# A change to a kernel

A Trainium2 kernel in raw Bass. Each change is traced through the code before it is run; then its result is given, and at the end why.

## The inputs

From the reference program:

~~~python
kernel_name = 'mk_adaln_attn_ffn_d1_seqx_r4_091a1c'
~~~

The reference program's inputs, by name, type and shape:

~~~text
x: float32 [32, 64, 1024]
itok_B_8_3872: int32 [32]
itok_B_0_15: int32 [32]
L0_cond_log_dt: float32 [64]
L0_cond_C: float32 [64, 64, 2]
L0_cond_log_A_real: float32 [64, 64]
L0_cond_A_imag: float32 [64, 64]
L0_cond_D: float32 [64]
L0_attn_Wq: float32 [1024, 1024]
L0_attn_Wk: float32 [256, 1024]
L0_attn_Wv: float32 [256, 1024]
L0_attn_Wo: float32 [1024, 1024]
L0_cond2_weights: float32 [16, 64, 64]
L0_ffn_W_base: float32 [1024, 1024]
L0_ffn_gate_W: float32 [8, 1024]
L0_ffn_A: float32 [8, 8, 1024]
L0_ffn_B: float32 [8, 1024, 8]
~~~

## The kernel

This version passes the check below. Parts that the changes do not touch are left out, as marked.

~~~python
from contextlib import ExitStack
import concourse.bass as bass
import numpy as np
from concourse import mybir
F32 = mybir.dt.float32
F32R = mybir.dt.float32r
I32 = mybir.dt.int32
U32 = mybir.dt.uint32
ALU = mybir.AluOpType
ACT = mybir.ActivationFunctionType
AX_X = mybir.AxisListType.X
P = 128
NB, S, L = 32, 64, 1024
TOK = NB * S
NJ = L // P
NMODE = 64
HD, NKV, REP = 32, 8, 4
NG = NKV // 4
NQT = NG * REP
NPAIR = NB // 2
NE, RANK = 8, 8
NPROJ = NE + NE * RANK
NBASE = NPROJ + L
HALF_OUT = L // 2
BLK = HALF_OUT
# ... lines 26 to 30 left out
HALF = P // 2
GP = HGRP // 2
KROW = P - 1 + L
# ... lines 34 to 80 left out
def build(nc, x_conv, x_nat, lens, cond, modes, d_skip,
          w_qk, w_v, w_o, w_cond, w_ffn, w_b, consts, out):
    ctx = ExitStack()
    with ctx:
# ... lines 85 to 95 left out
        x1_dram = nc.dram_tensor("x1_scratch", [TOK, L], F32, kind="Internal").ap()
        ps = ctx.enter_context(nc.psum_tensor("ps", [P, 8, 512], F32))
# ... lines 98 to 108 left out
        TR = 3
        toep = sb("toep", [P, TR, L + HALF], F32, s1)
# ... lines 111 to 135 left out
        VR = 4
# ... lines 137 to 162 left out
        xr = [block_at(f"xr_{n}", 18 + 4 * n, [P, L]) for n in range(3)]
# ... lines 164 to 174 left out
        def unit_tiles(name, table, dt):
            ends = [table[u // 2][u % 2 * 2:u % 2 * 2 + 2] for u in range(14)]
            return [block_at(f"{name}_{u}", b0, [P, b1 - b0 + 1, BLK], dt) for u, (b0, b1) in enumerate(ends)]
# ... lines 178 to 182 left out
        def wb(part, idx, t):
            tile = wb_tiles[part][2 * idx + t // 2]
            return tile[:, t % 2 * (tile.shape[1] - 1), :]
# ... lines 186 to 190 left out
        x1 = [block_at(f"x1_{n}", at, [P, L]) for n, at in enumerate((54, 58, 22, 26))]
# ... lines 192 to 197 left out
        bexp_hi = block_at("bexp_hi", 52, [2 * NH, L], F32R)
        bexp_lo = block_at("bexp_lo", 60, [2 * NH, L], F32R)
        bexp_raw = block_at("bexp_raw", 50, [2 * NH, L])
# ... lines 201 to 217 left out
        st_x1, st_last = signals("st_x1", 3), signal("st_last")
# ... lines 219 to 250 left out
        pe_p, pe_x, v_sum_out, v_wts = [signal(n) for n in ("pe_p", "pe_x", "v_sum_out", "v_wts")]
        v_causal = signal("v_causal")
        def bank(n):
            return ps[:, n, :]
        PASSES = ((0, 0), (0, 1), (1, 0))
# ... lines 256 to 260 left out
        def load_parameters(sp):
            for half in (slice(0, NMODE), slice(NMODE, P)):
# ... lines 263 to 286 left out
        def step_heads(step):
            return slice(step * GP, (step + 1) * GP) if step < 2 else slice((step - 1) * HGRP, step * HGRP)
        def step_cols(step):
            return slice(step * P, (step + 1) * P) if step < 2 else slice(0, GC)
# ... lines 291 to 305 left out
        def exponents(gp, g):
# ... lines 307 to 309 left out
            hs = slice(g * HGRP, (g + 1) * HGRP)
            for i, r in enumerate(("rho32", "rho")):
# ... lines 312 to 330 left out
        def first_factors(gp):
            gp.wait_ge(a_set, 6)
            gp.tensor_tensor(M("den"), M("den"), M("aim2"), ALU.add).then_inc(g_den, 1)
# ... lines 334 to 337 left out
            gp.tensor_tensor(M("em"), M("em"), M("tanh"), ALU.add)
            link(gp, gp.tensor_tensor(M("u"), M("u"), M("ua"), ALU.add))
            gp.tensor_tensor(M("tanh"), M("e1"), M("e1"), ALU.add)
# ... lines 341 to 353 left out
        def phase_rates(v):
# ... lines 355 to 358 left out
            chain(v, v.tensor_scalar(M("k"), M("th"), 1.0 / TWO_PI, ROUND, ALU.mult, ALU.add))
            chain(v, v.tensor_scalar(M("k"), M("k"), ROUND, None, ALU.subtract))
            chain(v, v.scalar_tensor_tensor(M("t0"), M("k"), -PI_A, M("th"), ALU.mult, ALU.add))
            chain(v, v.scalar_tensor_tensor(M("t1"), M("k"), -PI_B, M("t0"), ALU.mult, ALU.add))
            chain(v, v.scalar_tensor_tensor(M("r"), M("k"), -PI_C, M("t1"), ALU.mult, ALU.add))
            chain(v, v.tensor_scalar(M("vr"), M("r"), 1.0 / TWO_PI, None, ALU.mult))
            chain(v, v.tensor_scalar(M("t0"), M("vr"), float(HB), ROUND, ALU.mult, ALU.add))
# ... lines 366 to 368 left out
        def phase_turns(v, step):
            part = step_cols(step)
            for i, r in enumerate(("v32", "vr")):
# ... lines 372 to 374 left out
            for i, half in enumerate((0, 0, 1)):
                v.tensor_scalar(rn[:, i, part], ph[:, half, part], C("off")[:, i:i + 1], ROUND, ALU.add, ALU.add).then_inc(v_ph, 1)
        def phase_fractions(v, step):
            part = step_cols(step)
            v.wait_ge(v_ph, 5 * step + 5)
            for i, half in enumerate((0, 0, 1)):
# ... lines 381 to 385 left out
        def first_tables(v):
# ... lines 387 to 398 left out
            v.tensor_tensor(M("cr"), M("t0"), M("t1"), ALU.add)
            chain(v, v.tensor_tensor(M("ci"), M("th"), M("k"), ALU.subtract))
        def tables(v, step):
            part, hs = step_cols(step), step_heads(step)
            for i, c in enumerate(("cr", "ci")):
# ... lines 404 to 414 left out
        def first_kernels_pe(pe, half):
            pe.wait_ge(v_tab, half + 1)
            pe.wait_ge(g_rtab, half + 1)
            cols = step_cols(half)
            pe.matmul(ps[:, 6, cols], ltab[:, cols], rtab[:, cols], start=True, stop=True).then_inc(pe_k, 1)
        def first_kernels_out(v, half):
# ... lines 421 to 425 left out
            v.tensor_tensor(k0, k0, along(d_at[:, 0, half:half + 1], GP), ALU.add).then_inc(v_k, 1)
        def store_first_kernels(eng, half):
            eng.wait_ge(v_k, half + 1)
            heads = kpad.ap()[half * GP:(half + 1) * GP, P - 1:P - 1 + L].rearrange("k (a b) -> k a b", b=HB)
# ... lines 430 to 433 left out
        def kernels_pe(pe, g):
            pe.wait_ge(v_tab, 2 * (g + 1))
            pe.wait_ge(v_ke, step_of(g))
            for u in range(2):
                cols = slice(u * P, (u + 1) * P)
                for r in range(2):
                    rows = slice(r * HALF, (r + 1) * HALF)
                    mm = pe.matmul(ps[:, 6 + r, cols], ltab[rows, cols], rtab[rows, cols], start=True, stop=True)
            mm.then_inc(pe_k, 1)
        def stored_before(g):
            return 16 * 2 * ((g + 1) // 2)
        def kernels_out(v, g):
# ... lines 446 to 457 left out
            v.tensor_tensor(k, k, high, ALU.add).then_inc(v_ke, 1)
            v.wait_ge(v_ke, step_of(g) + 1)
            k0 = k.rearrange("p u (i b) -> p u i b", b=HB)[:, :, :, 0]
            v.tensor_tensor(k0, k0, along(d_at[:, g, :], GP), ALU.add).then_inc(v_k, 1)
        def store_kernels(eng, g):
            eng.wait_ge(v_k, step_of(g) + 1)
            heads = kpad.ap()[g * HGRP:(g + 1) * HGRP, P - 1:P - 1 + L].rearrange("(u k) (a b) -> k a u b", u=2, b=HB)
# ... lines 465 to 483 left out
        FIRST_ROWS = [(0, 2 * P + HALF), (2 * P + HALF, NJ // 2 * P + HALF), (NJ // 2 * P + HALF, L + HALF)]
        ROW_HALVES = [(0, (L + HALF) // 2), ((L + HALF) // 2, L + HALF)]
# ... lines 486 to 504 left out
        W_COLS = NJ * P // W_PIECES
        def conv_loads(sp):
# ... lines 507 to 510 left out
            for n in range(1, S // 2):
# ... lines 512 to 519 left out
                if 0 <= part < 3:
                    cols = slice(piece * W_COLS, (piece + 1) * W_COLS)
                    source = w_v[:, part * NJ * P:(part + 1) * NJ * P] if part < 2 else w_qk[0]
                    sp.dma_start(wraw[:, part, cols], source[:, cols]).then_inc(ld_w[part // 2 * 2], 16)
        def wide(pe, n, c, d, start, stop=False):
            at = d * P + (1 - c) * HALF
            for r in range(2):
                rows = slice(r * HALF, (r + 1) * HALF)
                mm = pe.matmul(ps[:, 2 * (n % 3) + r, d * NB:NJ * NB], toep[rows, n % TR, at:at + P],
                               xc[rows, n // XH % XR, 1 - c, n % XH, 0:(NJ - d) * NB],
                               start=start, stop=stop)
            return mm
        def narrow(pe, n, c, d, start, stop=False):
            for half in range(2):
                at = d * P + (1 + half - c) * HALF
                for r in range(2):
                    rows = slice(r * HALF, (r + 1) * HALF)
                    mm = pe.matmul(ps[half * HALF:(half + 1) * HALF, 2 * (n % 3) + r, d * NB:NJ * NB], toep[rows, n % TR, at:at + HALF],
                                   xc[rows, n // XH % XR, 1 - c, n % XH, 0:(NJ - d) * NB],
                                   start=start, stop=stop)
            return mm
        TILES = [(d, c) for d in range(NJ) for c in range(2)]
        WIDE, NARROW = TILES[:NJ + 1], TILES[NJ + 1:]
        def convolve(pe, n):
# ... lines 544 to 551 left out
            if n % 2 == 0:
                for d, c in WIDE:
# ... lines 554 to 557 left out
                    mm = wide(pe, n, c, d, start=((d, c) == WIDE[0]))
                for d, c in NARROW:
                    mm = narrow(pe, n, c, d, start=False, stop=((d, c) == NARROW[-1]))
            else:
                for d, c in [WIDE[0]] + NARROW:
                    mm = narrow(pe, n, c, d, start=((d, c) == WIDE[0]))
                if n == 1:
                    kernels_pe(pe, 1)
                for d, c in WIDE[1:]:
                    mm = wide(pe, n, c, d, start=False, stop=((d, c) == WIDE[-1]))
            mm.then_inc(pe_conv, 1)
# ... lines 569 to 658 left out
        def w_slot(m):
            return slice(0, 2) if m < 0 else slice((m + 2) % WR, (m + 2) % WR + 1)
# ... lines 661 to 694 left out
        def kq_bank(n):
            m, g = ORDER[n]
            return bank(4 * (m % 2) + g) if n < TAIL else bank(4 + (n - TAIL) % 4)
# ... lines 698 to 714 left out
        def combine_tw(v, c):
# ... lines 716 to 721 left out
            v.tensor_tensor(b[0], b[3], b[0], ALU.add).then_inc(v_tw, 1)
            v.wait_ge(v_tw, 4 * c + 3)
            v.tensor_tensor(b[2], b[2], b[0], ALU.subtract).then_inc(v_tw, 1)
        def qkv_transfers(sp):
# ... lines 726 to 738 left out
            for i, (m, g) in enumerate(ORDER):
# ... lines 740 to 779 left out
        def qkv_matmuls(pe):
# ... lines 781 to 785 left out
            def value_tile(h, b0, b1, s0, s1):
                out = ps[:, h, :].rearrange("p (b s) -> p b s", s=S)[:, 0:b1 - b0, s0:s1]
                out = out if b0 == 0 else bank(h + NG * (b0 // 8))
                for j in range(NJ):
                    for a, b in PASSES:
                        mm = pe.matmul(out, wv[a][:, j, h * P:(h + 1) * P], y[b][:, j, b0:b1, s0:s1],
                                       start=(j == 0 and a + b == 0), stop=(j == NJ - 1 and a == 1))
                return mm
# ... lines 794 to 803 left out
            for g in range(1, 4):
                for h in range(NG):
                    mm = value_tile(h, 8 * g, 8 * g + 8, 0, S)
                    mm.then_inc(pe_v, 1) if (g, h) != (3, NG - 1) else mm.then_inc(pe_unit, 1)
            for n, (m, g) in enumerate(ORDER):
# ... lines 809 to 823 left out
                for j in range(NJ):
                    for a, b in PASSES:
                        mm = pe.matmul(kq_bank(n), w[a][:, j, :], yt[b][:, j, g * 512:(g + 1) * 512],
                                       start=(j == 0 and a + b == 0), stop=(j == NJ - 1 and a == 1))
                mm.then_inc(pe_m, 1) if g < 3 else mm.then_inc(pe_unit, 1)
# ... lines 829 to 853 left out
        def qkv_rope(v):
# ... lines 855 to 857 left out
            for n in range(NVB):
                v_ready(v, n)
                staging_free(v, n)
                v.transpose(rf[:, n % SR, :], bank(n)).then_inc(v_v, 1)
# ... lines 862 to 907 left out
        def qkv_rope_sin(gp):
            for n in range(4 * NU):
# ... lines 910 to 936 left out
                gp.tensor_tensor(rf[:, (NVB + n) % SR, :], rot[:, n % RR, :], rc[:, n % RR, :], ALU.add).then_inc(g_rsum, 1)
# ... lines 938 to 957 left out
        def load_kv(sp, i):
# ... lines 959 to 963 left out
            for quad in range(4):
                G = quad // 2
# ... lines 966 to 1012 left out
        def scores(pe, u):
# ... lines 1014 to 1020 left out
            for rep in range(REP):
                for G in range(NG):
                    for g in range(4):
                        rows = slice(g * HD, (g + 1) * HD)
                        mm = pe.matmul(ps[G * S:(G + 1) * S, g, rep * S:(rep + 1) * S], q_sb[i % 2][rows, b, G * REP + rep, :],
                                       kc[rows, i % 2, G, b * S:(b + 1) * S], start=True, stop=True)
            mm.then_inc(pe_s, 1)
        def values(pe, u):
# ... lines 1029 to 1036 left out
            for j in range(2):
                for g in range(4):
                    for quad in range(4):
# ... lines 1040 to 1042 left out
                        rows = slice(quad * HB, (quad + 1) * HB)
                        mm = pe.matmul(ps[g * HD:(g + 1) * HD, quad, 256:384], vc[rows, i % VR, g, 2 * b + j, :],
                                       probs[rows, g, :, j, :], start=(j == 0), stop=(j == late))
            mm.then_inc(pe_o, 1)
# ... lines 1047 to 1066 left out
        def project(pe, i, n):
# ... lines 1068 to 1074 left out
            for at in range(3 * NQT):
                t, (a, c) = at // 3, PASSES[at % 3]
# ... lines 1077 to 1079 left out
                mm = pe.matmul(ps[:, 6 + n, :], heads, wo(c, t)[:, n, :],
                               start=(at == 0), stop=(at == 3 * NQT - 1))
            mm.then_inc(pe_y, 1)
# ... lines 1083 to 1093 left out
        def scale(v, u):
            v.wait_ge(pe_s, u + 1)
            v.scalar_tensor_tensor(sc[:, u % CR, :].rearrange("p (g k) -> p g k", g=4), ps[:, 0:4, 0:256], INV_SQRT,
                                   across(causal[:].rearrange("p r k -> p (r k)"), 4), ALU.mult, ALU.add).then_inc(v_sc, 1)
# ... lines 1098 to 1106 left out
        def sums(v, u):
            v.wait_ge(a_exp, u + 1)
            v.tensor_reduce(stat[:, u % CR, 1, :], sc_groups(u), AX_X, ALU.add).then_inc(v_sum, 1)
# ... lines 1110 to 1119 left out
        def attention_softmax(v):
            for w in STEPS:
                if w == 4:
                    v.wait_ge(ld_cond, 16)
                    for b in range(2):
                        r = slice(b * S, (b + 1) * S)
                        v.tensor_scalar(cidx[r, :], cidx_i[r, b::2], float(S), C("chan")[r, :],
                                                    ALU.mult, ALU.add).then_inc(v_cidx, 1)
# ... lines 1128 to 1144 left out
        def add_residual(gp, i, n):
# ... lines 1146 to 1148 left out
            gp.tensor_tensor(x, pr[:, n, :], x, ALU.add).then_inc(g_x1, 1)
# ... lines 1150 to 1168 left out
        def take_projection(act, i, n):
            act.wait_ge(pe_y, 2 * i + n + 1)
            if i > 0:
                act.wait_ge(g_x1, 2 * (i - 1) + n + 1)
            act.activation(pr[:, n, :], bank(6 + n), ACT.Copy).then_inc(a_pr, 1)
        def attention_hi(act):
            for w in STEPS:
                if w > FIRST:
                    take_projection(act, (w - 1) // 2 - 1, (w - 1) % 2)
                if w < NUNIT:
                    o_hi(act, w)
                if w + 2 < NUNIT:
                    exponentials(act, w + 2)
                if w in W4_STEPS:
                    w4_hi(act, W4_STEPS[w])
                if w == NUNIT:
                    x_raw(act, 0)
                    x_hi(act, 0)
            gate_weights_hi(act)
            w4_hi(act, 6)
            w4_hi(act, 7)
            take_projection(act, NPAIR - 1, 1)
        def load_x1(sp, i):
            if i >= 4:
                sp.wait_ge(st_out[(i - 4) % 4], 16 * ((i - 4) // 4 + 1))
            if i in (2, 3):
                last = NPAIR - 3 + i - 2
                sp.wait_ge(st_x1[last % 3], 16 * (last // 3 + 1))
            if i >= NPAIR - 3:
                sp.wait_ge(st_x1[i % 3], 16 * (i // 3 + 1))
            sp.dma_start(x1[i % 4][:], x1_dram[i * P:(i + 1) * P, :]).then_inc(ld_x1[i % 4], 16)
        NP = NPAIR // 2
        A11, S1, S2, S4, S3, A12, A22 = range(NOP)
        BUILD = (A11, S1, A12, A22, S2, S4, S3)
        BASE1, BASE2 = slice(NPROJ, NPROJ + HALF_OUT), slice(NPROJ + HALF_OUT, NBASE)
        T2_ROW, T1_ROW, T4_ROW, T3_ROW = range(4)
        W4_GP = (7, 9, 11, 13)
        def w4_source(u):
            idx, t = u // 2, slice(u % 2 * 2, u % 2 * 2 + 2)
            late = slice(4 + t.start, 4 + t.stop)
            return (w_ffn[:, t, BASE1], t_dram[:, T1_ROW, t, :], t_dram[:, T2_ROW, t, :], w_ffn[:, late, BASE2],
                    t_dram[:, T3_ROW, t, :], w_ffn[:, late, BASE1], t_dram[:, T4_ROW, t, :])[idx]
        def load_w4(sp, u):
            if u >= W4_RING:
                sp.wait_ge(a_w4, u - W4_RING + 1)
            sp.dma_start(wb_unit(wb_raw[u]), w4_source(u)).then_inc(ld_w4[u % W4_RING], 16)
        def w4_hi(act, u):
            act.wait_ge(ld_w4[u % W4_RING], 16 * (u // W4_RING + 1))
            if u >= 6:
                act.wait_ge(pe_y, 2 * NPAIR - 1 if u < 8 else 2 * NPAIR)
            act.activation(wb_unit(wb_tiles[0][u]), wb_unit(wb_raw[u]), ACT.Copy).then_inc(a_w4, 1)
        def w4_lo(eng, u):
            eng.wait_ge(a_w4, u + 1)
            ins = eng.tensor_tensor(wb_unit(wb_tiles[1][u]), wb_unit(wb_raw[u]),
                                    wb_unit(wb_tiles[0][u]).bitcast(F32), ALU.subtract)
            ins.then_inc(g_w4 if u in W4_GP else v_w4, 1)
        def w4_split(pe, idx):
            units = range(2 * idx + 2)
            pe.wait_ge(a_w4, 2 * idx + 2)
            pe.wait_ge(v_w4, sum(u not in W4_GP for u in units))
            if idx >= 3:
                pe.wait_ge(g_w4, sum(u in W4_GP for u in units))
        def gate_weights(v):
            v.wait_ge(ld_wg, 16)
            v.tensor_tensor(wd_raw[:, :, 1, :], wg_raw[:, 4:NJ, 1, :], wg_raw[:, 0:4, 1, :], ALU.subtract).then_inc(v_wd, 1)
            v.wait_ge(v_wd, 1)
            v.wait_ge(a_wg, 1)
            v.tensor_tensor(wg[:, :, 1, :], wg_raw[:, :, 1, :], wg[:, :, 0, :].bitcast(F32), ALU.subtract).then_inc(v_wg, 1)
            v.wait_ge(a_wg, 2)
            v.tensor_tensor(wd[:, :, 1, :], wd_raw[:, :, 1, :], wd[:, :, 0, :].bitcast(F32), ALU.subtract).then_inc(v_wg, 1)
        def gate_weights_hi(act):
            act.wait_ge(ld_wg, 16)
            act.activation(wg[:, :, 0, :], wg_raw[:, :, 1, :], ACT.Copy).then_inc(a_wg, 1)
            act.wait_ge(v_wd, 1)
            act.activation(wd[:, :, 0, :], wd_raw[:, :, 1, :], ACT.Copy).then_inc(a_wg, 1)
        def ffn_transfers(sp):
            for i in range(NP):
                for k in range(2):
                    tile = 2 * i + k
                    if i < NP - 1 or k == 0:
# ... lines 1249 to 1255 stand in the diff
                    if 2 * i + k + 4 < NPAIR:
# ... lines 1257 to 1263 stand in the diff
                pe.wait_ge(ld_cmix, 16 * NPAIR)
                pe.wait_ge(v_sc, NUNIT)
                pe.wait_ge(a_othi, NUNIT)
                pe.wait_ge(v_otlo, NUNIT)
            for t in range(NJ):
                for half in range(2):
                    for b in range(2):
                        rows, at = slice(b * S, (b + 1) * S), t * P + half * HALF
                        mm = pe.matmul(ps[half * HALF:(half + 1) * HALF, tile % 2 * 2 + b, t * S:(t + 1) * S],
                                       x1[tile % 4][rows, at:at + HALF], craw[rows, tile, :], start=True, stop=True)
            mm.then_inc(pe_mix, 1)
        def mixed(k, half):
            return ps[:, 2 * k:2 * k + 2, half * 4 * S:(half + 1) * 4 * S].rearrange("p b (t d) -> p b t d", d=S)
        def by_batch(ap):
            return ap.rearrange("p t (b d) -> p b t d", b=2)
        def xf(i, op, part):
            return xf_tiles[i % 2][op][part]
        def xs(i, op):
            return xs_tiles[i % 2][op][:]
        def combine_x(v, i):
            v.wait_ge(a_xraw, 4 * i + 2)
            v.tensor_tensor(xs(i, S1), xs(i, A22), xs(i, S3), ALU.add).then_inc(v_xs, 1)
            v.wait_ge(a_xraw, 4 * i + 3)
            v.wait_ge(v_xs, 4 * i + 1)
            v.tensor_tensor(xs(i, S3), xs(i, A11), xs(i, S3), ALU.subtract).then_inc(v_xs, 1)
            v.tensor_tensor(xs(i, S2), xs(i, S1), xs(i, A11), ALU.subtract).then_inc(v_xs, 1)
            v.wait_ge(a_xraw, 4 * i + 4)
            v.wait_ge(v_xs, 4 * i + 3)
            v.tensor_tensor(xs(i, S4), xs(i, A12), xs(i, S2), ALU.subtract).then_inc(v_xs, 1)
        COMBINED = {S1: 1, S3: 2, S2: 3, S4: 4}
        def x_raw(act, i):
            act.wait_ge(pe_mix, 2 * i + 2)
            if i == 1:
                act.wait_ge(st_x1[0], 16 * 6)
                act.wait_ge(g_p4, 1)
            for op, k, half in ((S3, 1, 0), (A22, 1, 1), (A11, 0, 0), (A12, 0, 1)):
                act.activation(by_batch(xs(i, op)), mixed(k, half), ACT.Copy).then_inc(a_xraw, 1)
        def x_hi(act, i):
            for op in BUILD:
                if op in COMBINED:
                    act.wait_ge(v_xs, 4 * i + COMBINED[op])
                else:
                    act.wait_ge(a_xraw, 4 * i + 4)
                act.activation(xf(i, op, 0)[:], xs(i, op), ACT.Copy).then_inc(a_xfhi, 1)
        def hi_made(eng, i, op):
            eng.wait_ge(a_xfhi, NOP * i + BUILD.index(op) + 1)
        def lo(eng, i, op):
            hi_made(eng, i, op)
            return eng.tensor_tensor(xf(i, op, 1)[:], xs(i, op), xf(i, op, 0)[:].bitcast(F32), ALU.subtract)
        def x_lo(v, i):
            v.wait_ge(v_xs, 4 * i + 4)
            for op in (A11, A12, A22):
                lo(v, i, op).then_inc(v_xflo, 1)
        def combined_lo(gp, i):
            for op, used in ((S1, S2), (S2, S4), (S4, S4), (S3, S3)):
                gp.wait_ge(v_xs, 4 * i + COMBINED[used])
                lo(gp, i, op).then_inc(g_xflo, 1)
        def split(pe, i, op):
            hi_made(pe, i, op)
            if op in COMBINED:
                pe.wait_ge(g_xflo, 4 * i + (S1, S2, S4, S3).index(op) + 1)
            else:
                pe.wait_ge(v_xflo, 3 * i + (A11, A12, A22).index(op) + 1)
        def sum_bank(i):
            return bank(4 if i % 2 == 0 else 7)
        def other_bank(i):
            return sum_bank(i + 1)
        D_BANK, C_BANK = bank(5), bank(6)
        def product(pe, i, idx, dst, start=False):
            split(pe, i, idx)
            if i == 0:
                w4_split(pe, idx)
            for t in range(4):
                for a, c in PASSES:
                    mm = pe.matmul(dst, xf(i, idx, a)[:, t, :], wb(c, idx, t),
# ... lines 1339 to 1344 stand in the diff
                split(pe, i, op)
            pe.wait_ge(v_xs, 4 * i + 4)
            if i == 0:
                pe.wait_ge(v_wg, 2)
            for k, parts in enumerate((((A11, wg, 0), (A12, wg, 4)), ((S1, wg, 0), (A22, wd, 0)))):
                for op, w, first in parts:
                    for t in range(4):
                        for part in range(2):
                            mm = pe.matmul(gate_bank[:, k, :], xf(i, op, part)[:, t, :], w[:, first + t, :, :].rearrange("p a n -> p (a n)"),
                                           start=(op in (A11, S1) and t + part == 0), stop=(op in (A12, A22) and t + part == 4))
            mm.then_inc(pe_g, 1)
        def turned_h(i):
            return other_bank(i)[:, 0:2 * P]
        def turn_h(pe, i):
            pe.wait_ge(v_h, i + 1)
            for k in range(2):
                mm = pe.transpose(turned_h(i)[:, k * P:(k + 1) * P], hw[:, k, :, :].rearrange("p a n -> p (a n)"), C("ident"))
            mm.then_inc(pe_ht, 1)
        def experts(pe, k, half, dst, start):
            cols = slice(half * HALF_OUT, (half + 1) * HALF_OUT)
            pe.matmul(dst, ht[:, k, :], bexp_hi[:, cols], start=start, stop=False, skip_group_check=not start)
            return pe.matmul(dst, ht[:, k, :], bexp_lo[:, cols], start=False, stop=True, skip_group_check=not start)
        def added(pe, n):
            if n > 0:
                pe.wait_ge(v_sum_out, n)
        def ffn_matmuls(pe):
            for i in range(NP):
                added(pe, 8 * (i - 1) + 5)
                product(pe, i, 0, sum_bank(i), start=True)
                gates_and_ranks(pe, i)
                added(pe, 8 * (i - 1) + 6)
                product(pe, i, 1, D_BANK, start=True)
                added(pe, 8 * i + 1)
                product(pe, i, 2, sum_bank(i))
                if i + 1 < NP:
                    pe.wait_ge(v_gate, GATE_STEPS * i + 1)
                    mix_channels(pe, 2 * i + 2)
                    mix_channels(pe, 2 * i + 3)
                added(pe, 8 * i + 2)
                product(pe, i, 3, D_BANK)
                if i == 0:
                    pe.wait_ge(a_pr, 2 * NPAIR)
                turn_h(pe, i)
                added(pe, 8 * i + 3)
                product(pe, i, 4, sum_bank(i))
                if i == 0:
                    pe.wait_ge(a_p4, 1)
                    pe.wait_ge(g_p4, 1)
                pe.wait_ge(a_hthi, i + 1)
                pe.wait_ge(v_htlo, i + 1)
                experts(pe, 0, 0, C_BANK, start=True)
                experts(pe, 0, 1, D_BANK, start=False)
                experts(pe, 1, 1, other_bank(i), start=True).then_inc(pe_x, 1)
# ... lines 1398 to 1404 stand in the diff
            for i in range(NP):
                act.wait_ge(v_gate, GATE_STEPS * i + 3)
                act.activation(gt[:, 1, :, :], gt[:, 0, :, :], ACT.Exp).then_inc(a_gate, 1)
                if i == 0:
                    act.wait_ge(ld_p4, 16 * 2)
                    act.activation(bexp_hi[:], bexp_raw[:], ACT.Copy).then_inc(a_p4, 1)
                    w4_hi(act, 10)
                    w4_hi(act, 11)
                if i + 1 < NP:
                    x_raw(act, i + 1)
                act.wait_ge(pe_ht, i + 1)
                act.activation(ht[:].rearrange("p k n -> p (k n)"), turned_h(i), ACT.Copy).then_inc(a_hthi, 1)
                if i == 0:
                    w4_hi(act, 12)
                    w4_hi(act, 13)
                if i + 1 < NP:
                    x_hi(act, i + 1)
        def ffn_lo(gp):
            w4_lo(gp, 9)
            gp.wait_ge(a_p4, 1)
            gp.tensor_tensor(bexp_lo[:], bexp_raw[:], bexp_hi[:].bitcast(F32), ALU.subtract).then_inc(g_p4, 1)
            w4_lo(gp, 11)
            w4_lo(gp, 13)
            for i in range(1, NP):
                combined_lo(gp, i)
        GATE_STEPS = 16
        def gate_link(v, i, k, ins):
            ins.then_inc(v_gate, 1)
            v.wait_ge(v_gate, GATE_STEPS * i + k)
        def gate_choice(v, i):
            v.wait_ge(pe_g, i + 1)
            logits = gsum[:, :, 0:NE]
            gate_link(v, i, 1, v.tensor_reduce(gsum[:], gate_bank.rearrange("p k (a c) -> p k c a", a=2), AX_X, ALU.add))
            gate_link(v, i, 2, v.tensor_reduce(gs[:, 0, :], logits, AX_X, ALU.max))
            v.tensor_tensor(gt[:, 0, :, :], logits, along(gs[:, 0, :], NE), ALU.subtract).then_inc(v_gate, 1)
            v.wait_ge(a_gate, i + 1)
            gate_link(v, i, 4, v.tensor_reduce(gs[:, 1, :], gt[:, 1, :, :], AX_X, ALU.add))
            gate_link(v, i, 5, v.reciprocal(gs[:, 2, :], gs[:, 1, :]))
            gate_link(v, i, 6, v.tensor_tensor(gt[:, 2, :, :], gt[:, 1, :, :], along(gs[:, 2, :], NE), ALU.mult))
            v.max(gt[:, 3, 0, :], gt[:, 2, 0, :]).then_inc(v_gate, 1)
            gate_link(v, i, 8, v.max(gt[:, 3, 1, :], gt[:, 2, 1, :]))
            v.max_index(gi[:, 0, :], gt[:, 3, 0, :], gt[:, 2, 0, :]).then_inc(v_gate, 1)
            v.max_index(gi[:, 1, :], gt[:, 3, 1, :], gt[:, 2, 1, :]).then_inc(v_gate, 1)
        def four(ap):
            return ap.to_broadcast([P, 2, 2, NE])
        def gate_weights_of_tokens(v, i):
            first = gt[:, 3, :, 0:2]
            v.tensor_tensor(gs[:, 3, :], gt[:, 3, :, 0], gt[:, 3, :, 1], ALU.add).then_inc(v_gate, 1)
            v.wait_ge(v_gate, GATE_STEPS * i + 10)
            gate_link(v, i, 12, v.tensor_copy(gt[:, 4, :, :], gi[:]))
            gate_link(v, i, 13, v.tensor_tensor(ge[:], four(C("iota8").unsqueeze(1).unsqueeze(1)), four(gt[:, 4, :, 0:2].unsqueeze(3)), ALU.is_equal))
            v.reciprocal(gs[:, 4, :], gs[:, 3, :]).then_inc(v_gate, 1)
            v.tensor_tensor(ge[:], ge[:], four(first.unsqueeze(3)), ALU.mult).then_inc(v_gate, 1)
            v.wait_ge(v_gate, GATE_STEPS * i + 15)
            gate_link(v, i, 16, v.tensor_tensor(gt[:, 5, :, :], ge[:, :, 0, :], ge[:, :, 1, :], ALU.add))
            v.scalar_tensor_tensor(gt[:, 0, :, :], gt[:, 5, :, :], SCALING, along(gs[:, 4, :], NE), ALU.mult, ALU.mult).then_inc(v_wts, 1)
            v.wait_ge(v_wts, i + 1)
            if i > 0:
                v.wait_ge(pe_ht, i)
            for copy in range(2):
                ins = v.tensor_tensor(hw[:, :, copy, :].rearrange("p k (e r) -> p k e r", r=RANK),
                                      gsum[:, :, NE:NPROJ].rearrange("p k (e r) -> p k e r", r=RANK),
                                      gt[:, 0, :, :].unsqueeze(3).to_broadcast([P, 2, NE, RANK]), ALU.mult)
            ins.then_inc(v_h, 1)
        def add_to(v, i, k, half, src):
            x = x1[(2 * i + k) % 4][:, half * HALF_OUT:(half + 1) * HALF_OUT]
            v.tensor_tensor(x, src, x, ALU.add).then_inc(v_sum_out, 1)
        def add_again(v, i, done, k, half, src):
            v.wait_ge(v_sum_out, 8 * i + done)
            add_to(v, i, k, half, src)
        def ffn_sums(v):
            for i in range(NP):
                v.wait_ge(pe_p, 7 * i + 1)
                add_to(v, i, 0, 0, sum_bank(i))
                if i == 0:
                    w4_lo(v, 8)
                gate_choice(v, i)
                v.wait_ge(pe_p, 7 * i + 2)
                add_to(v, i, 1, 1, D_BANK)
                gate_weights_of_tokens(v, i)
                v.wait_ge(pe_p, 7 * i + 3)
                add_to(v, i, 0, 1, sum_bank(i))
                if i == 0:
                    w4_lo(v, 10)
                if i + 1 < NP:
                    combine_x(v, i + 1)
                v.wait_ge(a_hthi, i + 1)
                v.tensor_tensor(ht[NH:, :, :].rearrange("p k n -> p (k n)"), turned_h(i)[NH:, :],
                                ht[NH:, :, :].rearrange("p k n -> p (k n)").bitcast(F32), ALU.subtract).then_inc(v_htlo, 1)
                if i == 0:
                    w4_lo(v, 12)
                if i + 1 < NP:
                    x_lo(v, i + 1)
                v.wait_ge(pe_p, 7 * i + 5)
                add_again(v, i, 2, 1, 1, sum_bank(i))
                v.wait_ge(pe_x, i + 1)
                add_again(v, i, 4, 1, 1, other_bank(i))
# ... lines 1502 to 1509 stand in the diff
            load_parameters(sp)
            conv_loads(sp)
            qkv_transfers(sp)
            attention_transfers(sp)
            ffn_transfers(sp)
        @block.gpsimd
        def _(gp):
            first_exponents(gp)
            conv_lo(gp)
            qkv_rope_sin(gp)
            attention_scale(gp)
            ffn_lo(gp)
        @block.scalar
        def _(act):
            decay_rates(act)
            first_magnitudes_and_sines(act)
            conv_hi(act)
            qkv_hi(act)
            attention_hi(act)
            ffn_hi(act)
        @block.vector
        def _(v):
            phase_rates(v)
            first_tables(v)
            conv_masks(v)
            qkv_rope(v)
            attention_softmax(v)
            ffn_sums(v)
        @block.tensor
        def _(pe):
            conv_matmuls(pe)
            qkv_matmuls(pe)
            attention_matmuls(pe)
            ffn_matmuls(pe)
def _layouts(i):
    def head_rows(w, heads):
        return w.reshape(-1, HD, L)[heads].reshape(-1, L)
    def feature_major(w):
        return w.reshape(-1, NJ, P).transpose(2, 1, 0)
    x = i["x"]
    q_heads = np.array([(4 * G + g) * REP + r for G in range(NG) for r in range(REP) for g in range(4)])
    wqk = np.concatenate([i["L0_attn_Wk"], head_rows(i["L0_attn_Wq"], q_heads)])
    wo = i["L0_attn_Wo"].reshape(L, -1, HD)[:, q_heads].reshape(L, NQT, P)
    ffn = np.concatenate([i["L0_ffn_gate_W"], i["L0_ffn_A"].reshape(NE * RANK, L), i["L0_ffn_W_base"]])
    return [
        x.reshape(NB, S, NJ, P)[..., ::-1].transpose(3, 1, 2, 0).reshape(P, S, NJ * NB),
        x.reshape(TOK, L),
        i["itok_B_8_3872"], i["itok_B_0_15"],
        np.stack([np.broadcast_to(i["L0_cond_log_dt"][:, None], (S, NMODE)), i["L0_cond_log_A_real"],
                  i["L0_cond_A_imag"], i["L0_cond_C"][..., 0], i["L0_cond_C"][..., 1]]).transpose(2, 0, 1),
        i["L0_cond_D"],
        wqk.reshape(NG + NQT, P, NJ, P).transpose(0, 3, 2, 1).reshape(NG + NQT, P, NJ * P),
        feature_major(i["L0_attn_Wv"]).reshape(P, -1),
        wo.transpose(2, 1, 0),
        i["L0_cond2_weights"],
        feature_major(ffn),
        i["L0_ffn_B"].transpose(0, 2, 1).reshape(NE * RANK, L),
        constants(),
    ]
def kernel(**inputs):
    import concourse.bacc as bacc
    from concourse.bass_utils import run_bass_kernel_spmd
    nc = bacc.Bacc("TRN2", target_bir_lowering=False, num_devices=1)
    arrays, args = {}, []
    for n, a in enumerate(_layouts({k: np.asarray(v) for k, v in inputs.items()})):
        a = np.ascontiguousarray(a)
        arrays[f"in_{n}_dram"] = a
        args.append(nc.dram_tensor(f"in_{n}_dram", a.shape, mybir.dt.from_np(a.dtype), kind="ExternalInput").ap())
    out = nc.dram_tensor("out_dram", (TOK, L), F32, kind="ExternalOutput").ap()
    build(nc, *args, out)
    r = run_bass_kernel_spmd(nc, [arrays], core_ids=[0])
    return r.results[0]["out_dram"].reshape(NB, S, L)
~~~

## The check

Each version is built for the chip and then run in the instruction-level simulator with its race detector on. The run must end, and the outputs must be finite and agree with the reference within bounds. A version can fail by a data race, a semaphore race, a deadlock, NaN or inf, wrong values, a read of memory that it has not written, or a refusal by the build. The simulator fills memory that was never written with NaN and refuses most reads of bytes that still belong to an earlier tile.

## Change 1, to the kernel above

~~~diff
--- before.py
+++ after.py
@@ -1249,7 +1249,7 @@
                         sp.wait_ge(v_sum_out, 8 * i + 7 + k)
                         sp.dma_start(out[tile * P:(tile + 1) * P, :], x1[tile % 4][:]).then_inc(st_out[tile % 4], 16)
                     else:
-                        for done, cols in ((5, slice(HALF_OUT, L)), (8, slice(0, HALF_OUT))):
+                        for done, cols in ((5, slice(HALF_OUT, L)), (8, LAST_COLS[0]), (9, LAST_COLS[1])):
                             sp.wait_ge(v_sum_out, 8 * i + done)
                             sp.dma_start(out[tile * P:, cols], x1[tile % 4][:, cols]).then_inc(st_last, 16)
                 for k in range(2):
@@ -1257,7 +1257,7 @@
                         load_x1(sp, 2 * i + k + 4)
             for tile in range(NPAIR - 4, NPAIR - 1):
                 sp.wait_ge(st_out[tile % 4], 16 * (tile // 4 + 1))
-            sp.wait_ge(st_last, 16 * 2)
+            sp.wait_ge(st_last, 16 * 3)
         def mix_channels(pe, tile):
             pe.wait_ge(ld_x1[tile % 4], 16 * (tile // 4 + 1))
             if tile == 0:
@@ -1339,6 +1339,14 @@
                                    start=(start and t == 0 and a + c == 0), stop=(t == 3 and a == 1),
                                    skip_group_check=not start)
             mm.then_inc(pe_p, 1)
+        LAST_COLS = (slice(0, 256), slice(256, HALF_OUT))
+        def last_product(pe, i, cols):
+            split(pe, i, 6)
+            for t in range(4):
+                for a, c in PASSES:
+                    mm = pe.matmul(sum_bank(i)[:, cols], xf(i, 6, a)[:, t, :], wb(c, 6, t)[:, cols],
+                                   start=False, stop=(t == 3 and a == 1), skip_group_check=True)
+            mm.then_inc(pe_p, 1)
         gate_bank = bank(0)[:, 0:4 * NPROJ].rearrange("p (k c) -> p k c", k=2)
         def gates_and_ranks(pe, i):
             for op in (A11, A12, S1, A22):
@@ -1398,7 +1406,11 @@
                 product(pe, i, 5, C_BANK)
                 added(pe, 8 * i + 4)
                 experts(pe, 1, 0, sum_bank(i), start=False)
-                product(pe, i, 6, sum_bank(i))
+                if i + 1 < NP:
+                    product(pe, i, 6, sum_bank(i))
+                else:
+                    for cols in LAST_COLS:
+                        last_product(pe, i, cols)
         def ffn_hi(act):
             for u in range(8, 10):
                 w4_hi(act, u)
@@ -1502,8 +1514,14 @@
                 add_again(v, i, 3, 0, 1, D_BANK)
                 v.wait_ge(pe_p, 7 * i + 6)
                 add_again(v, i, 1, 0, 0, C_BANK)
-                v.wait_ge(pe_p, 7 * i + 7)
-                add_to(v, i, 1, 0, sum_bank(i))
+                if i + 1 < NP:
+                    v.wait_ge(pe_p, 7 * i + 7)
+                    add_to(v, i, 1, 0, sum_bank(i))
+                else:
+                    for n, cols in enumerate(LAST_COLS):
+                        v.wait_ge(pe_p, 7 * i + 7 + n)
+                        x = x1[(2 * i + 1) % 4][:, cols]
+                        v.tensor_tensor(x, sum_bank(i)[:, cols], x, ALU.add).then_inc(v_sum_out, 1)
         block = ctx.enter_context(nc.Block())
         @block.sync
         def _(sp):
~~~

### Trace

1. The diff in order.
- `ffn_transfers`: the store of the last tile's columns 0:512 becomes two stores, waiting `v_sum_out` 8i+8 and 8i+9, on `st_last`.
- The closing wait on `st_last` goes from 32 to 48.
- New `LAST_COLS` (0:256, 256:512) and `last_product`: matmuls on column slices of `sum_bank(i)`, with one `pe_p` increment per call.
- `ffn_matmuls`: for the last i, `product(pe, i, 6, ...)` is replaced by two `last_product` calls.
- `ffn_sums`: for the last i, one add becomes two, waiting `pe_p` 7i+7 and 7i+8. Each adds a slice of `sum_bank(i)` into `x1`.

2. Names and loop bounds. `NB = 32` gives `NPAIR = 16` and `NP = 8`, so the last trip is i = 7. `LAST_COLS` is assigned in `build` after `ffn_transfers` is defined, but that function runs only inside the `block` section, so the closure finds the name bound. `last_product` uses `split`, `xf`, `wb`, `sum_bank` and `PASSES`, all in scope. This closes.

3. Semaphore `v_sum_out`. Does the ninth increment shift any count? In trips 0 to 6 there are eight adds each, so trip 7 starts at 56. Its adds are: k=0 half 0 (57), D k=1 half 1 (58), sum k=0 half 1 (59), sum k=1 half 1 (60), other k=1 half 1 (61), D k=0 half 1 (62), C k=0 half 0 (63), then the two new ones (64, 65). The stores wait 63 for tile 14; for tile 15 they wait 61, 64 and 65. Tile 15 half 1 receives adds 58, 60 and 61, so 61 is enough. Tile 15 half 0 receives only the final adds: columns 0:256 at 64 and 256:512 at 65. No trip 8 exists to be offset. The counts agree.

4. DMA against VectorE. The store at 64 reads `x1[3][:, 0:256]` while the second add writes `x1[3][:, 256:512]`. The byte ranges are disjoint, and the output slices are disjoint as well. Three DMAs share `st_last`, and the only wait is for the full 48. The Trainium skill's page on DMA warns about intermediate values of a shared semaphore; only the total of all three increments can meet this wait, so it closes.

5. Semaphore `pe_p`. Seven products per trip give 49 before trip 7. Products 0 to 5 of that trip bring it to 55, and the two calls bring 56 and 57. VectorE waits 7*7+7 = 56, then 57. There is no wait that nothing can meet, and no cycle: the second `last_product` waits only through `split`, whose values `a_xfhi` and the `v_xflo` count for A22 are already met on the first call.

6. Operands. `wb(c, 6, t)` returns a 2-D slice of 512 columns, and `[:, cols]` gives 256. The destination is `[P, 256]` of one bank, matching the moving width. Bits: product 0 with `start=True` set the written bits over all 512 columns of `sum_bank`, and products 2 and 4 and `experts(pe, 1, 0, ...)` accumulated there. `start=False` therefore adds on both halves. Splitting by columns computes the same sums per element: four t by three `PASSES` each. Values are unaffected, and index 6 is `A22`, as before.

7. `x1` write order on VectorE. The new add reads and writes `x1[15 % 4 = 3]` columns in half 0. Earlier adds to tile 15 in this trip touched half 1 only, so no same-engine read-after-write arises. The `x1` tile came from `load_x1`, already ordered for `mix_channels` and the earlier adds.

8. PSUM access between the two halves. `sum_bank(7)` is `bank(4 if i % 2 == 0 else 7)`, which is bank 7. On TensorE the sequence is:
   - 12 matmuls into `ps[:, 7, 0:256]`, the last with `.then_inc(pe_p, 1)` reaching 56;
   - at once 12 matmuls into `ps[:, 7, 256:512]`, ending at 57.

   VectorE at 56 runs `v.tensor_tensor(x, sum_bank(i)[:, cols], x, ALU.add)` reading `ps[:, 7, 0:256]`, all 128 partitions. Does anything hold the second run of matmuls until that read ends? The loop `for cols in LAST_COLS: last_product(pe, i, cols)` contains no `added(...)`, and `split` waits only on SBUF splits. Nothing holds it.

9. Do disjoint columns excuse this? Each bank is 2 KiB per partition, 512 fp32, so both halves sit in one bank and in all four quadrants. The Trainium skill's PSUM page states that a TensorE write with a VectorE read on the same bank and quadrant at once raises a collision even at disjoint columns, and that the reader mostly gets wrong data; its rule is to guard by bank and quadrant, not by address. Nothing orders the pair here.

10. Is the overlap real? The increment to 56 fires as the last matmul of the first slice completes. The next 12 matmuls of 256 columns stream directly behind it, while VectorE needs only its semaphore wait to start reading 256 columns. `pe_p` at 55 was reached before `experts`, and VectorE's preceding add of `C_BANK` may delay it. That add is one 512-column operation, started at 55, and TensorE runs two expert matmuls plus 12 more before 56, so VectorE is probably waiting. Even a late VectorE would have no semaphore forming an order.

11. Comparison with how nearby lines treat the bank: `added(pe, 8 * i + 4)` precedes `experts(pe, 1, 0, sum_bank(i), ...)`, and `added(pe, 8 * i + 1)` precedes `product(pe, i, 2, sum_bank(i))`. Every earlier TensorE return to bank 7 follows the read of that bank. The removed single product needed no wait, because its add came after the whole bank was written. The split created a pair that had no counterpart.

12. Weighing. Counts, names, bits, stores and values all close. The one open fault is TensorE writing bank 7 columns 256:512 while VectorE reads bank 7 columns 0:256, unordered in either direction and likely simultaneous on the last trip. The remaining doubt is whether the detector judges PSUM by bank or by bytes; by bytes the version would be clean. The forecast is a PSUM bank conflict reported in the final trip.

Verdict before the run: it fails with a data race (chance of passing: 29 in 100).

### Result

The version failed with a data race.

~~~text
PsumBankConflict: PSUM bank conflict (core 0): DVE READ(ps) and the earlier PE WRITE(ps) both use PSUM bank 7, partitions 0-31, and nothing orders them: the earlier instruction is PE instruction #6863 and engine DVE is only synchronized with PE instructions through #6851.
Prior Instruction I-11842 :  PE Matmult out=[dt.float32@ps_set+3840:[[4096, 128], [1, 256]]] in=[dt.float32r@wb_hi_13_set+768:[[1024, 128], [1, 256]], dt.float32r@xf_1_6_1_set+384:[[512, 128], [1, 128]]] start_tensor_calc=False stop_tensor_calc=True tile_size=(128, 128) tile_position=(0, 0)  update:S[pe_p]++1
Current Instruction I-4147 : DVE TensorTensor wait:S[pe_p]>=56 out=[dt.float32@x1_3_set:[[1024, 128], [1, 256]]] in=[dt.float32@ps_set+3584:[[4096, 128], [1, 256]], dt.float32@x1_3_set:[[1024, 128], [1, 256]]] op=AluOpType.add  update:S[v_sum_out]++1
~~~

## Trying a fix

Steps 8 and 9 found it: PE #6863, ending the 256:512 slice (+3840), and the DVE read of 0:256 (+3584, `pe_p` 56) share bank 7. The second `last_product` must wait for `v_sum_out` 8i+8 = 64; the split stores stay.

~~~diff
--- before.py
+++ after.py
@@ -1410,5 +1410,7 @@
                     product(pe, i, 6, sum_bank(i))
                 else:
-                    for cols in LAST_COLS:
+                    for n, cols in enumerate(LAST_COLS):
+                        if n > 0:
+                            added(pe, 8 * i + 8)
                         last_product(pe, i, cols)
         def ffn_hi(act):
~~~

The second slice's matmuls now follow the add that brings `v_sum_out` to 64, and the add of columns 256:512 still waits for `pe_p` 57, so bank 7 has one user at a time. No cycle forms: add 64 needs only `pe_p` 56, which the first slice supplies. Increment 65 follows the new wait through 57. The stores keep their counts. What remains is a fault that the bank conflict hid, which looks unlikely. Chance of passing: 93 in 100.

The patched version passed the check.

The pass confirms that one wait closes the conflict, and with it the trace's counts, stores and values; the patched version was not run on a chip. The patch cures the fault: the second slice's writes now follow the first slice's read. It gives up the overlap of the second slice's matmuls with the first add. Both stores of the split stay, so the first can still run beside the second slice.

## Why change 1 failed

The rule is the Trainium skill's, on its PSUM page: TensorE writes and VectorE reads are to be kept apart by bank and quadrant, not by address. Before the change, one product raised `pe_p` once, after its last write to the bank, and VectorE read only then. On a chip an actual overlap raises a collision, disjoint columns included, and mostly returns wrong data to the reader. Change 1 itself was not run on a chip.

The trace in hindsight. The forecast was right, and steps 8 and 9 decided it. The counts of step 3 (56 before the trip, 57 to 65 in it) and of step 5 (49, 55, 56, 57) recount correctly, and the patched version passed with them unchanged. The result settles the doubt left in step 12, "whether the detector judges PSUM by bank or by bytes": it judges by bank and partitions, since the named ranges are disjoint. Step 10's overlap in time is an estimate; the message shows only missing order.

To carry over. When a matmul group whose result VectorE or ScalarE reads is split so that the read can start earlier, check whether the parts share a PSUM bank and quadrant. If they do, the later part's writes need an order against the earlier part's read, or the parts must go to different banks or quadrants; disjoint columns are not enough.
